# A change to a kernel

A Trainium2 kernel in raw Bass. Each change is traced through the code before it is run; then its result is given, and at the end why.

## The inputs

From the reference program:

~~~python
kernel_name = 'mk_early_fusion_d2_tok_img512_r4_1bf166'
~~~

The reference program's inputs, by name, type and shape:

~~~text
x: float32 [32, 3, 96, 96]
txt: float32 [32, 77, 128]
L0_tok_W_main: float32 [64, 768]
L0_tok_b_main: float32 [64]
L0_tok_W_sx: float32 [16, 768]
L0_tok_b_sx: float32 [16]
L0_tok_W_sy: float32 [16, 768]
L0_tok_b_sy: float32 [16]
L0_tok_ln_g: float32 [128]
L0_tok_ln_b: float32 [128]
L0_attn_qkv1_w: float32 [128, 384]
L0_attn_qkv2_w: float32 [128, 384]
L0_attn_proj_w: float32 [128, 128]
L0_attn_conv1_w: float32 [16, 6]
L0_attn_conv1_b: float32 [16]
L0_attn_conv2_w: float32 [4, 16]
L0_attn_conv2_b: float32 [4]
L0_attn_chain_logit: float32 []
L0_ffn_Wg: float32 [128, 8]
L0_ffn_W1: float32 [8, 128, 256]
L0_ffn_b1: float32 [8, 256]
L0_ffn_W2: float32 [8, 256, 128]
L0_ffn_b2: float32 [8, 128]
L1_attn_Wq: float32 [128, 128]
L1_attn_bq: float32 [128]
L1_attn_Wk: float32 [128, 128]
L1_attn_bk: float32 [128]
L1_attn_Wv: float32 [128, 128]
L1_attn_bv: float32 [128]
L1_attn_Wo: float32 [128, 128]
L1_attn_bo: float32 [128]
L1_attn_rel_k: float32 [137, 16]
L1_attn_rel_v: float32 [137, 16]
L1_ffn_router_w: float32 [128, 8]
L1_ffn_router_b: float32 [8]
L1_ffn_Wi: float32 [8, 128, 512]
L1_ffn_Wh: float32 [8, 128, 512]
L1_ffn_b: float32 [8, 512]
L1_ffn_Wo: float32 [8, 128, 128]
L1_ffn_bo: float32 [8, 128]
~~~

## The kernel

This version passes the check below. Parts that the changes do not touch are left out, as marked.

~~~python
from contextlib import ExitStack, contextmanager
import numpy as np
import concourse.bass as bass
from concourse import mybir
F32 = mybir.dt.float32
F16 = mybir.dt.float16
ALU = mybir.AluOpType
ACT = mybir.ActivationFunctionType
AX_X = mybir.AxisListType.X
B = 32
NT = 36
TX = 77
N = NT + TX
D = 128
H = 8
DK = D // H
LN_EPS = 1e-5
BANK = 512
HB = 4
class Steps:
    def __init__(self, engine, sem, loop=0, per=0):
        self.engine, self.sem, self.base, self.per, self.n = engine, sem, loop * per, per, 0
# ... lines 23 to 37 left out
    def sb(self, name, shape, dtype=F32):
        return self.ctx.enter_context(self.nc.sbuf_tensor(f"{self.name}_{name}", shape, dtype))
    def sem(self, name):
        self.sems.append(self.nc.alloc_semaphore(f"{self.name}_{name}"))
        return self.sems[-1]
    def block(self):
        return self.nc.Block()
# ... lines 45 to 72 left out
        bias = ph.sb("bias", [D, 1])
        gain = ph.sb("gain", [NT, D])
        shift = ph.sb("shift", [NT, D])
# ... lines 76 to 78 left out
        loads, txt_in, out_ready, tokT_ready, rows_ready = (ph.sem(s) for s in (
            "loads", "txt_in", "out_ready", "tokT_ready", "rows_ready"))
        var_ready, std_ready, stats_done, dve_step = (ph.sem(s) for s in (
            "var_ready", "std_ready", "stats_done", "dve_step"))
# ... lines 83 to 145 left out
        var_ready, std_ready, stats_done, dve_step, rows_ready, turned, moved = (ph.sem(s) for s in (
            "var_ready", "std_ready", "stats_done", "dve_step", "rows_ready", "turned", "moved"))
        with ph.block() as block:
            @block.vector
            def _(dve):
                steps = Steps(dve, dve_step)
                ln_statistics(dve, steps, h, N, t, var_ready, std_ready, stats_done)
                for b in range(B):
                    dve.tensor_scalar(hn[:, b, :], h[:, b, :], t["mean"][:, b:b + 1], t["rstd"][:, b:b + 1],
                                      ALU.subtract, ALU.mult).then_inc(rows_ready, 1)
            @block.tensor
            def _(pe):
                for b in range(B):
                    pe.wait_ge(rows_ready, b + 1)
                    tr = pe.transpose(ps[:, b // 4, (b % 4) * N:(b % 4 + 1) * N], hn[:, b, :], ident[0:N, 0:N])
                    if b % 4 == 3:
                        tr.then_inc(turned, 1)
            @block.scalar
            def _(act):
                act.wait_ge(var_ready, 1)
                act.activation(t["std"][:], t["var"][:], ACT.Sqrt, bias=eps[0:N]).then_inc(std_ready, 1)
                for k in range(B // 4):
                    act.wait_ge(turned, k + 1)
                    act.activation(hT[:, 4 * k:4 * k + 4, :], ps[:, k, 0:4 * N].rearrange("p (b n) -> p b n", n=N),
                                   ACT.Copy).then_inc(moved, 1)
                act.wait_ge(moved, B // 4)
def signal(engine, instruction, sem, count):
    instruction.then_inc(sem, 1)
    engine.wait_ge(sem, count)
def logic_attention(nc, h, hT, ps, ident, dram):
    W = H * N
# ... lines 177 to 181 left out
    HALVES = 2 * GROUPS
# ... lines 183 to 185 left out
    with Phase(nc, "la") as ph:
        sb = ph.sb
        w_m, w_n = sb("w_m", [D, 2, 128]), sb("w_n", [D, 2, 128])
        w_v, w_out = sb("w_v", [D, 2 * D]), sb("w_out", [D, D])
# ... lines 190 to 193 left out
        one, tiny, zero = (sb(n, [128, 1]) for n in ("one", "tiny", "zero"))
# ... lines 195 to 198 left out
        xT = sb("xT", [D, N])
# ... lines 200 to 202 left out
        V = sb("V", [N, 2, 2 * D])
        S = [sb(f"S{i}", [N, 2, W]) for i in (1, 2)]
        P = [sb(f"P{i}", [N, W]) for i in (1, 2)]
        PT = [sb(f"PT{i}", [N, W]) for i in (1, 2)]
        top, total, inv = sb("top", [N, 3 * H]), sb("total", [N, 3 * H]), sb("inv", [N, 3 * H])
# ... lines 208 to 216 left out
        ET, transport, chain = mixC, sb("transport", [N, D]), sb("chain", [N, 2, D])
        y, yT = sb("y", [N, D]), sb("yT", [D, N])
# ... lines 219 to 226 left out
        loads = [(w_m, "la_w_m"), (w_n, "la_w_n"), (w_v, "la_w_v"), (w_out, "la_w_out"), (n_mask, "la_n_mask"),
                 (key_hot, "la_key_hot"), (w1_rows, "la_w1_rows"), (g_hot, "la_g_hot"), (w2_rows, "la_w2_rows"),
                 (b1, "la_b1")]
        ALL_IN = 16 * (len(loads) + 2)
        def col(i):
            return slice(i * N, (i + 1) * N)
        def banks(bank, parts=N):
# ... lines 234 to 238 left out
        def by_head(tile):
            return tile.rearrange("p (h n) -> p h n", h=H)
# ... lines 241 to 245 left out
            def image(b, k, more, before):
                for t in range(HALVES):
                    pair_step(b, k, t)
                    beside(b, k, t, more, before)
                last_step(b)
# ... lines 251 to 262 left out
                    sp.dma_start(tile[:], dram[name]).then_inc(s["consts_in"], 16)
# ... lines 264 to 282 left out
                def split(b, k, i):
                    pool.wait_ge(s[f"S{i + 1}_ready"], b + 1)
                    signal(pool, copy(maps[0:N, 2 + i, 0, :], S[i][:, k, :]), s["pool_step"], 2 * b + i + 1)
                    pool.tensor_tensor(maps[0:N, 2 + i, 1, :], S[i][:, k, :], maps[0:N, 2 + i, 0, :],
                                       ALU.subtract).then_inc(map_ready[2 + i], 1)
# ... lines 288 to 316 left out
                def project(b):
                    if since(b, 1):
                        pe.wait_ge(s["Cr_out"], b)
                    for bank, w in ((X, w_m), (X + 1, w_n)):
                        for t in range(2):
                            mm = pe.matmul(ps[:, bank, col(t)], w[:, t, :], hT[:, b, :], start=True, stop=True)
                    mm.then_inc(s["mn_made"], 1)
# ... lines 324 to 575 left out
                def largest(x, i):
                    return dve.tensor_reduce(top[:, H * i:H * i + H], by_head(x), AX_X, ALU.max)
# ... lines 578 to 633 left out
                    dve.tensor_tensor(y[:], y[:], chain[:, k], ALU.add).then_inc(s["y_ready"], 1)
                def add_output(b):
                    dve.wait_ge(s["out_made"], b + 1)
                    dve.tensor_tensor(h[:, b, :], ps[0:N, Y, 256:256 + D], h[:, b, :], ALU.add).then_inc(s["added"], 1)
# ... lines 638 to 736 left out
def expert_choice(nc, h, hT, ps, ident, dram):
    E, F, TOP = 8, 256, 2 * N // 8
    HALF = B // 2
    Q = 4
    with Phase(nc, "ec") as ph:
        sb = ph.sb
# ... lines 743 to 747 left out
        peak, total, inv = sb("peak", [N, B]), sb("total", [N, B]), sb("inv", [N, B])
        rows = sb("rows", [128, 2, N])
# ... lines 750 to 757 left out
        with ph.block() as block:
            @block.sync
            def _(sp):
                for tile, name in ((w_gate, "ec_w_gate"), (w1, "ec_w1"), (b1, "ec_b1"), (w2, "ec_w2"), (b2, "ec_b2")):
                    sp.dma_start(tile[:], dram[name]).then_inc(s["consts_in"], 16)
            @block.tensor
            def _(pe):
# ... lines 765 to 784 left out
                with pe.Fori(0, B // Q) as g:
                    def second(e):
                        pe.wait_ge(s["hid_ready"], 2 * E * g + 2 * e + 2)
                        pe.wait_ge(s["added"], 8 + E * g + e - 1)
                        for i in range(Q):
                            for c in range(2):
                                mm = pe.matmul(ps[0:N, 6 + e % 2, i * D:(i + 1) * D], hid[:, e % 2, c, i * N:(i + 1) * N],
# ... lines 792 to 804 left out
            def _(act):
                act.wait_ge(s["shifted"], 1)
                act.activation(gate[:], gate[:], ACT.Exp).then_inc(s["raised"], 1)
                with act.Fori(0, B // Q) as g:
                    for e in range(E):
                        for c in range(2):
# ... lines 811 to 813 left out
                            act.activation(hid[:, e % 2, c, :], ps[:, 2 + (2 * e + c) % 4, 0:Q * N], ACT.Gelu,
                                           bias=b1[:, e, c:c + 1]).then_inc(s["hid_ready"], 1)
            @block.vector
            def _(dve):
                steps = Steps(dve, s["dve_step"])
                steps.done(dve.memset(ones[:], 1.0))
                dve.wait_ge(s["scores_made"], 1)
                scores = ps[0:N, 0, 0:B * E].rearrange("p (b e) -> p b e", e=E)
                steps.done(dve.tensor_reduce(peak[:], scores, AX_X, ALU.max))
                dve.tensor_tensor(gate[:], scores, peak[:].unsqueeze(2).broadcast_to(wide), ALU.subtract).then_inc(s["shifted"], 1)
                dve.wait_ge(s["raised"], 1)
                steps.done(dve.tensor_reduce(total[:], gate[:], AX_X, ALU.add))
                steps.done(dve.reciprocal(inv[:], total[:]))
                dve.tensor_tensor(gate[:], gate[:], inv[:].unsqueeze(2).broadcast_to(wide), ALU.mult).then_inc(s["gate_ready"], 1)
# ... lines 828 to 844 left out
                dve.tensor_tensor(rows[:], rows[:], above[:], ALU.mult).then_inc(s["chosen"], 1)
                dve.wait_ge(s["turned_back"], 1)
                steps.done(dve.tensor_copy(gate[:], ps[0:N, 0, 0:B * E].rearrange("p (b e) -> p b e", e=E)))
                for j in range(8):
                    dve.wait_ge(s["bias_made"], j + 1)
                    part = h[:, Q * j:Q * j + Q, :]
                    signal(dve, dve.tensor_tensor(part, ps[0:N, 1 + j % 4, :].rearrange("p (b d) -> p b d", d=D), part,
                                                  ALU.add), s["added"], j + 1)
                with dve.Fori(0, B // Q) as g:
                    for e in range(E):
                        dve.wait_ge(s["out_made"], E * g + e + 1)
                        for i in range(Q):
                            row = h[:, g * Q + i, :]
                            one = dve.scalar_tensor_tensor(row, ps[0:N, 6 + e % 2, i * D:(i + 1) * D], gate[:, g * Q + i, e:e + 1],
                                                           row, ALU.mult, ALU.add)
                        signal(dve, one, s["added"], 8 + E * g + e + 1)
# ... lines 861 to 1116 stand in the diff
    PASSES = ((0, 0), (0, 1), (1, 0))
    m_dram = nc.dram_tensor("ls_masks", (T * E * K, N), F32, kind="Internal").ap()
    w_dram = nc.dram_tensor("ls_weights", (T * E * K, N), F32, kind="Internal").ap()
    with Phase(nc, "lr") as ph:
        sb = ph.sb
        w_route, b_route, order = sb("w_route", [D, E]), sb("b_route", [N, E]), sb("order", [N, E])
        logit, pick = sb("logit", [N, T, E]), sb("pick", [N, T, E])
        best, late = sb("best", [N, K, T]), sb("late", [N, T])
        ratio, weight = sb("ratio", [N, T]), sb("weight", [N, K, T])
        mask, wmask = sb("mask", [N, T, E, K]), sb("wmask", [N, T, E, K])
        turned = sb("turned", [128, 2, 4, N])
        names = "consts_in logits_made gap_ready ratio_ready masks_ready turned_made turned_ready stored dve_step".split()
        s = {n: ph.sem(n) for n in names}
        wide = [N, T, E]
        with ph.block() as block:
            @block.sync
            def _(sp):
                sp.dma_start(w_route[:], dram["ls_w_route"]).then_inc(s["consts_in"], 16)
                sp.dma_start(b_route[:], dram["ls_b_route"].partition_broadcast(N)).then_inc(s["consts_in"], 16)
                sp.dma_start(order[:], dram["ls_order"].partition_broadcast(N)).then_inc(s["consts_in"], 16)
                for i, out in enumerate((m_dram, w_dram)):
                    sp.wait_ge(s["turned_ready"], i + 1)
                    sp.dma_start(out.rearrange("(k p) n -> p k n", p=128), turned[:, i]).then_inc(s["stored"], 16)
                sp.wait_ge(s["stored"], 32)
            @block.tensor
            def _(pe):
                pe.wait_ge(s["consts_in"], 48)
                for b in range(T):
                    mm = pe.matmul(ps[0:N, 0, b * E:(b + 1) * E], hT[:, b, :], w_route[:], start=True, stop=True)
                mm.then_inc(s["logits_made"], 1)
                for i, m in enumerate((mask, wmask)):
                    pe.wait_ge(s["masks_ready"], i + 1)
                    for k in range(4):
                        tr = pe.transpose(ps[:, 1 + i, k * N:(k + 1) * N], m[:, 8 * k:8 * k + 8].rearrange("p t e k -> p (t e k)"),
                                          ident[0:N, 0:N])
                    tr.then_inc(s["turned_made"], 1)
            @block.scalar
            def _(act):
                act.wait_ge(s["gap_ready"], 1)
                act.activation(ratio[:], ratio[:], ACT.Exp).then_inc(s["ratio_ready"], 1)
                for i in range(2):
                    act.wait_ge(s["turned_made"], i + 1)
                    act.activation(turned[:, i], ps[:, 1 + i, 0:4 * N].rearrange("p (k n) -> p k n", k=4), ACT.Copy).then_inc(s["turned_ready"], 1)
            @block.vector
            def _(dve):
                steps = Steps(dve, s["dve_step"])
# ... lines 1163 to 1186 left out
        sb = ph.sb
        w_in, w_rec = sb("w_in", [D, E, 4, D]), sb("w_rec", [D, E, 4, D])
        bias = sb("bias", [D, E, 4])
        w_out, b_out = sb("w_out", [D, E, D]), sb("b_out", [E * K, D])
# ... lines 1191 to 1198 left out
        part, fresh, tc = sb("part", [D, C]), sb("fresh", [D, C]), sb("tc", [D, 2, C])
# ... lines 1200 to 1216 left out
                    sp.dma_start(tile[:], dram[name]).then_inc(s["consts_in"], 16)
# ... lines 1218 to 1264 left out
                def outputs(t, k):
                    pe.wait_ge(s["hc_ready"], E * t + E)
                    if since(t, 1):
                        pe.wait_ge(s["y_added"], t)
                    for e in range(E):
                        pe.matmul(ps[0:N, 7, 0:D], hc[:, e], w_out[:, e, :], start=(e == 0), stop=False)
                    pe.matmul(ps[0:N, 7, 0:D], w_row[:, k], b_out[:], start=False, stop=True).then_inc(s["y_made"], 1)
# ... lines 1272 to 1335 left out
                        signal(dve, dve.tensor_tensor(part[:], g[:, 1], cell[:, e], ALU.mult), s["dve_step"], n + 1)
                        signal(dve, dve.tensor_tensor(fresh[:], g[:, 0], g[:, 3], ALU.mult), s["dve_step"], n + 2)
# ... lines 1338 to 1354 left out
def build(nc, dram, out):
    with ExitStack() as ctx:
        def sb(name, shape):
            return ctx.enter_context(nc.sbuf_tensor(name, shape, F32))
        h = sb("h", [N, B, D])
        hT = sb("hT", [D, B, N])
        ident = sb("ident", [128, 128])
        eps = sb("eps", [128, 1])
        ps = ctx.enter_context(nc.psum_tensor("ps", [128, 8, BANK], F32))
# ... lines 1364 to 1367 left out
            def _(sp):
                sp.dma_start(ident[:], dram["ident"]).then_inc(const_in, 16)
                sp.wait_ge(const_in, 16)
            @block.vector
            def _(dve):
                dve.memset(eps[:], LN_EPS).then_inc(eps_set, 1)
                dve.wait_ge(eps_set, 1)
# ... lines 1375 to 1384 left out
        with nc.Block() as block:
            @block.sync
            def _(sp):
                sp.dma_start(out.rearrange("b t d -> t b d"), h[:]).then_inc(out_done, 16)
                sp.wait_ge(out_done, 16)
def host_layout(a):
    P = {}
# ... lines 1392 to 1403 left out
    for half in range(2):
# ... lines 1405 to 1419 left out
    stack = lambda *w: np.stack([m.reshape(D, 2, 4, DK) for m in w], axis=3).reshape(D, 2, 128)
# ... lines 1421 to 1437 left out
    P["ec_w2"] = a["L0_ffn_W2"].reshape(8, 2, 128, D).transpose(2, 0, 1, 3)
    b2 = np.zeros((16, 8, 16, D), np.float32)
    b2[np.arange(16), :, np.arange(16), :] = a["L0_ffn_b2"]
    P["ec_b2"] = b2.reshape(128, 16, D)
    for n, w in (("q", "Wq"), ("k", "Wk"), ("v", "Wv"), ("out", "Wo")):
        P["ra_w_" + n] = a["L1_attn_" + w]
    P["ra_b_q"], P["ra_b_k"] = a["L1_attn_bq"].reshape(D, 1), a["L1_attn_bk"].reshape(D, 1)
    P["ra_b_v"], P["ra_b_out"] = a["L1_attn_bv"], a["L1_attn_bo"]
# ... lines 1446 to 1455 stand in the diff
    for n, w in (("in", "Wi"), ("rec", "Wh")):
        P["ls_w_" + n] = a["L1_ffn_" + w].reshape(8, D, 4, D)[:, :, gate].transpose(1, 0, 2, 3)
    P["ls_bias"] = a["L1_ffn_b"].reshape(8, 4, D)[:, gate].transpose(2, 0, 1)
    P["ls_w_out"] = a["L1_ffn_Wo"].transpose(1, 0, 2)
    P["ls_b_out"] = np.repeat(a["L1_ffn_bo"], 2, axis=0)
    return {k: np.ascontiguousarray(v) for k, v in P.items()}
def kernel(**inputs):
    import concourse.bacc as bacc
# ... lines 1464 to 1466 left out
    dram = {k: nc.dram_tensor("in_" + k, v.shape, F32, kind="ExternalInput").ap() for k, v in arrays.items()}
# ... lines 1468 to 1471 left out
~~~

## The check

Each version is built for the chip and then run in the instruction-level simulator with its race detector on. The run must end, and the outputs must be finite and agree with the reference within bounds. A version can fail by a data race, a semaphore race, a deadlock, NaN or inf, wrong values, a read of memory that it has not written, or a refusal by the build. The simulator fills memory that was never written with NaN and refuses most reads of bytes that still belong to an earlier tile.

## Change 1, to the kernel above

~~~diff
--- before.py
+++ after.py
@@ -861,256 +861,293 @@
 def relative_attention(nc, h, hT, ps, ident, dram):
     J = 2 * N - 1
     W = H * N
-    SCALE = D ** -0.5
-    r_dram = nc.dram_tensor("ra_shift_scores", (B, N, H * J), F32, kind="Internal").ap()
-    e_dram = nc.dram_tensor("ra_shift_probs", (2, N, H * J), F32, kind="Internal").ap()
-    def skewed(dram_ap, i):
-        return bass.AP(dram_ap.tensor, i * (N * H * J) + N - 1, [[H * J - 1, N], [J, H], [1, N]])
-    with Phase(nc, "ra") as outer:
-        scores = outer.sb("scores", [N, B, W])
-        V = outer.sb("V", [N, B, D])
-        with Phase(nc, "rp") as ph:
-            sb = ph.sb
-            w_q, w_k, w_v = sb("w_q", [D, D]), sb("w_k", [D, D]), sb("w_v", [D, D])
-            b_q, b_k, b_v = sb("b_q", [D, 1]), sb("b_k", [D, 1]), sb("b_v", [N, D])
-            rel_k, head_mask = sb("rel_k", [D, J]), sb("head_mask", [D, H])
-            b_out = sb("b_out", [N, D])
-            xT, qT, kT = sb("xT", [D, N]), sb("qT", [D, N]), sb("kT", [D, N])
-            q_head = sb("q_head", [D, H, N])
-            shift = sb("shift", [N, 2, 4, 2 * J])
-            names = ("consts_in xT_ready q_made k_made qT_ready kT_ready q_head_ready V_ready scores_made "
-                     "scores_ready shift_made shift_dve shift_act shift_out0 shift_out1 bias_added").split()
-            s = {n: ph.sem(n) for n in names}
-            shift_out = (s["shift_out0"], s["shift_out1"])
-            loads = [(w_q, "ra_w_q"), (w_k, "ra_w_k"), (w_v, "ra_w_v"), (b_q, "ra_b_q"), (b_k, "ra_b_k"),
-                     (rel_k, "ra_rel_k"), (head_mask, "ra_head_mask")]
-            rows = [(b_v, "ra_b_v"), (b_out, "ra_b_out")]
-            ALL_IN = 16 * (len(loads) + len(rows))
-            with ph.block() as block:
-                @block.sync
-                def _(sp):
-                    for tile, name in loads:
-                        sp.dma_start(tile[:], dram[name]).then_inc(s["consts_in"], 16)
-                    for tile, name in rows:
-                        sp.dma_start(tile[:], dram[name].partition_broadcast(N)).then_inc(s["consts_in"], 16)
-                    for k in range(2):
-                        sp.wait_ge(shift_out[k], 16 * (B // 2))
-                @block.gpsimd
-                def _(pool):
-                    pool.wait_ge(s["consts_in"], ALL_IN)
-                    pool.tensor_tensor(h[:], h[:], b_out[:].unsqueeze(1).broadcast_to([N, B, D]), ALU.add).then_inc(s["bias_added"], 1)
-                    pool.tensor_copy(xT[:], hT[:, 0, :]).then_inc(s["xT_ready"], 1)
-                    with pool.Fori(1, B) as b:
-                        pool.wait_ge(s["q_made"], b)
-                        pool.tensor_copy(xT[:], hT[:, b, :]).then_inc(s["xT_ready"], 1)
-                @block.tensor
-                def _(pe):
-                    def image(b, first):
-                        if not first:
-                            pe.wait_ge(s["kT_ready"], b)
-                            pe.wait_ge(s["V_ready"], b)
-                        pe.matmul(ps[:, 7, 0:N], w_k[:], hT[:, b, :], start=True, stop=True).then_inc(s["k_made"], 1)
-                        pe.matmul(ps[:, 0, 0:N], w_q[:], hT[:, b, :], start=True, stop=True)
-                        pe.wait_ge(s["xT_ready"], b + 1)
-                        pe.matmul(ps[0:N, 0, 128:128 + D], xT[:], w_v[:], start=True, stop=True).then_inc(s["q_made"], 1)
-                        pe.wait_ge(s["kT_ready"], b + 1)
-                        pe.wait_ge(s["q_head_ready"], b + 1)
-                        if not first:
-                            pe.wait_ge(s["scores_ready"], b)
-                        for hd in range(H):
-                            mm = pe.matmul(ps[0:N, 1 + hd // HB, hd % HB * N:(hd % HB + 1) * N], q_head[:, hd, :], kT[:],
-                                           start=True, stop=True)
-                        mm.then_inc(s["scores_made"], 1)
-                        if not first:
-                            pe.wait_ge(s["shift_dve"], b)
-                            pe.wait_ge(s["shift_act"], b)
-                        for hd in range(H):
-                            mm = pe.matmul(ps[0:N, 3 + hd // 2, hd % 2 * J:(hd % 2 + 1) * J], q_head[:, hd, :], rel_k[:],
-                                           start=True, stop=True)
-                            if hd % 4 == 3:
-                                mm.then_inc(s["shift_made"], 1)
-                    pe.wait_ge(s["consts_in"], ALL_IN)
-                    image(0, True)
-                    with pe.Fori(1, B) as b:
-                        image(b, False)
-                @block.scalar
-                def _(act):
-                    def image(b, k, early):
-                        act.wait_ge(s["k_made"], b + 1)
-                        if not early or k:
-                            act.wait_ge(s["shift_made"], 2 * b)
-                        act.activation(kT[:], ps[:, 7, 0:N], ACT.Identity, bias=b_k[:]).then_inc(s["kT_ready"], 1)
-                        act.wait_ge(s["scores_made"], b + 1)
-                        act.activation(scores[:, b, :].rearrange("p (k c) -> p k c", k=2), ps[0:N, 1:3, 0:HB * N],
-                                       ACT.Copy).then_inc(s["scores_ready"], 1)
-                        act.wait_ge(s["shift_made"], 2 * b + 2)
-                        if not early:
-                            act.wait_ge(shift_out[k], 8 * b - 8 * k)
-                        act.activation(shift[:, k, 2:4, :], ps[0:N, 5:7, 0:2 * J], ACT.Copy).then_inc(s["shift_act"], 1)
-                        act.wait_ge(s["shift_dve"], b + 1)
-                        act.wait_ge(s["shift_act"], b + 1)
-                        act.dma_start(r_dram[b, :, :], shift[:, k].rearrange("p a c -> p (a c)")).then_inc(shift_out[k], 16)
-                    act.wait_ge(s["consts_in"], ALL_IN)
-                    image(0, 0, True)
-                    image(1, 1, True)
-                    with act.Fori(2, B - 1, 2) as b:
-                        image(b, 0, False)
-                        image(b + 1, 1, False)
-                @block.vector
-                def _(dve):
-                    def image(b, k, early):
-                        dve.wait_ge(s["q_made"], b + 1)
-                        signal(dve, dve.tensor_scalar(qT[:], ps[:, 0, 0:N], b_q[:], SCALE, ALU.add, ALU.mult), s["qT_ready"], b + 1)
-                        if not early or k:
-                            dve.wait_ge(s["shift_made"], 2 * b)
-                        dve.tensor_tensor(q_head[:], qT[:].unsqueeze(1).broadcast_to([D, H, N]),
-                                          head_mask[:].unsqueeze(2).broadcast_to([D, H, N]), ALU.mult).then_inc(s["q_head_ready"], 1)
-                        dve.tensor_tensor(V[:, b, :], ps[0:N, 0, 128:128 + D], b_v[:], ALU.add).then_inc(s["V_ready"], 1)
-                        dve.wait_ge(s["shift_made"], 2 * b + 1)
-                        if not early:
-                            dve.wait_ge(shift_out[k], 8 * b - 8 * k)
-                        dve.tensor_copy(shift[:, k, 0:2, :], ps[0:N, 3:5, 0:2 * J]).then_inc(s["shift_dve"], 1)
-                    dve.wait_ge(s["consts_in"], ALL_IN)
-                    image(0, 0, True)
-                    image(1, 1, True)
-                    with dve.Fori(2, B - 1, 2) as b:
-                        image(b, 0, False)
-                        image(b + 1, 1, False)
-        with Phase(nc, "rv") as ph:
-            sb = ph.sb
-            w_out, rel_v = sb("w_out", [D, D]), sb("rel_v", [N, 2, DK])
-            zero = hT[0:N].rearrange("p b n -> p (b n)")[:, 0:H * J]
-            bent = sb("bent", [N, 2, W])
-            z = sb("z", [N, W])
-            E = sb("E", [N, 2, W])
-            Ej = sb("Ej", [N, 2, H * J])
-            top, total, inv = sb("top", [N, H]), sb("total", [N, H]), sb("inv", [N, 2, H])
-            ET, EjT = sb("ET", [N, W]), sb("EjT", [N, 2, W])
-            y, yT = sb("y", [N, D]), sb("yT", [D, N])
-            names = ("consts_in zeroed bent_in0 bent_in1 summed shifted raised inv_ready E_out0 E_out1 Ej_in0 Ej_in1 "
-                     "ET_made ET_ready EjT_made0 EjT_made1 EjT_ready0 EjT_ready1 y_made y_ready yT_made yT_ready out_made "
-                     "added zero_set dve_step").split()
-            s = {n: ph.sem(n) for n in names}
-            bent_in, E_out, Ej_in = ([s[f"{n}{k}"] for k in range(2)] for n in ("bent_in", "E_out", "Ej_in"))
-            def lagged(engine, front, back):
-                front(0, 0, True)
-                front(1, 1, True)
-                back(0, 0, True)
-                front(2, 0, False)
-                back(1, 1, True)
-                with engine.Fori(3, B - 4, 2) as b:
-                    front(b, 1, False)
-                    back(b - 1, 0, False)
-                    front(b + 1, 0, False)
-                    back(b, 1, False)
-                for b in (B - 3, B - 2, B - 1):
-                    front(b, b % 2, False)
-                    back(b - 1, 1 - b % 2, False)
-                back(B - 1, 1, False)
-            def turn(b, k):
-                return 8 * b - 8 * k + 16
-            with ph.block() as block:
-                @block.sync
-                def _(sp):
-                    sp.dma_start(w_out[:], dram["ra_w_out"]).then_inc(s["consts_in"], 16)
-                    sp.dma_start(rel_v[:], dram["ra_rel_v"]).then_inc(s["consts_in"], 16)
-                    sp.wait_ge(s["zero_set"], 1)
-                    for k in range(2):
-                        sp.dma_start(e_dram[k, :, :], zero).then_inc(s["zeroed"], 16)
-                    sp.wait_ge(s["zeroed"], 32)
-                    def store_and_reload(b, k, early):
-                        sp.wait_ge(s["raised"], b + 1)
-                        if not early:
-                            sp.wait_ge(Ej_in[k], turn(b, k) - 16)
-                        sp.dma_start(skewed(e_dram, k), E[:, k, :].rearrange("p (h n) -> p h n", h=H)).then_inc(E_out[k], 16)
-                        sp.wait_ge(E_out[k], turn(b, k))
-                        if not early:
-                            sp.wait_ge(s["EjT_made1"], b - 1)
-                        sp.dma_start(Ej[:, k, :], e_dram[k, :, :]).then_inc(Ej_in[k], 16)
-                    for b in range(B):
-                        store_and_reload(b, b % 2, b < 2)
-                @block.tensor
-                def _(pe):
-                    pe.wait_ge(s["consts_in"], 32)
-                    def image(b, k, first):
-                        pe.wait_ge(s["raised"], b + 1)
-                        for hd in range(H):
-                            tr = pe.transpose(ps[0:N, hd // HB, hd % HB * N:(hd % HB + 1) * N], E[:, k, hd * N:(hd + 1) * N],
-                                              ident[0:N, 0:N])
-                        tr.then_inc(s["ET_made"], 1)
-                        pe.wait_ge(Ej_in[k], turn(b, k))
-                        for c, lo, hi in ((0, 0, N), (1, N, J)):
-                            for hd in range(H):
-                                tr = pe.transpose(ps[0:hi - lo, 3 + 2 * c + hd // HB, hd % HB * N:(hd % HB + 1) * N],
-                                                  Ej[:, k, hd * J + lo:hd * J + hi], ident[0:N, 0:N])
-                            tr.then_inc(s[f"EjT_made{c}"], 1)
-                        pe.wait_ge(s["ET_ready"], b + 1)
-                        pe.wait_ge(s["EjT_ready0"], b + 1)
-                        pe.wait_ge(s["EjT_ready1"], b + 1)
-                        for hd in range(H):
-                            out = ps[0:N, 2, hd * DK:(hd + 1) * DK]
-                            c = slice(hd * N, (hd + 1) * N)
-                            pe.matmul(out, ET[:, c], V[:, b, hd * DK:(hd + 1) * DK], start=True, stop=False)
-                            pe.matmul(out, EjT[:, 0, c], rel_v[:, 0, :], start=False, stop=False)
-                            mm = pe.matmul(out, EjT[0:J - N, 1, c], rel_v[0:J - N, 1, :], start=False, stop=True)
-                        mm.then_inc(s["y_made"], 1)
-                        pe.wait_ge(s["y_ready"], b + 1)
-                        pe.transpose(ps[0:D, 7, 0:N], y[:], ident[0:N, 0:N]).then_inc(s["yT_made"], 1)
-                        pe.wait_ge(s["yT_ready"], b + 1)
-                        pe.matmul(ps[0:N, 7, 128:128 + D], yT[:], w_out[:], start=True, stop=True).then_inc(s["out_made"], 1)
-                    image(0, 0, True)
-                    image(1, 1, False)
-                    with pe.Fori(2, B - 1, 2) as b:
-                        image(b, 0, False)
-                        image(b + 1, 1, False)
-                @block.scalar
-                def _(act):
-                    def load_bent(b, k):
-                        act.dma_start(bent[:, k, :].rearrange("p (h n) -> p h n", h=H), skewed(r_dram, b)).then_inc(bent_in[k], 16)
-                    def front(b, k, early):
+    SCALE_COLS = 2
+    G4 = -(-N // 4)
+    CHUNK = 8
+    CHUNKS = -(-N // CHUNK)
+    HALVES = ((0, 16), (16, G4))
+    Q4 = 4
+    with Phase(nc, "ra") as ph:
+        sb = ph.sb
+        weights = sb("weights", [N, H, B, N])
+        q_room = sb("q_room", [128, 2 * B * N])
+        k_room = sb("k_room", [128, 4 * G4 * B])
+        V = sb("V", [N, B, D])
+        w_q, w_k, w_v, w_out = (sb(n, [D, D]) for n in ("w_q", "w_k", "w_v", "w_out"))
+        b_q, b_k, b_v, b_out = sb("b_q", [D, 1]), sb("b_k", [D, 1]), sb("b_v", [N, D]), sb("b_out", [N, D])
+        rel_k, q_scale, q_bias = sb("rel_k", [D, J]), sb("q_scale", [D, 2]), sb("q_bias", [D, 2])
+        half_mask = sb("half_mask", [D, 2])
+        top, total, inv = sb("top", [N, 2, H]), sb("total", [N, 2, H]), sb("inv", [N, 2, H])
+        q = q_room[:].rearrange("p (t b n) -> p t b n", t=2, b=B)
+        kT = k_room[:, 0:B * N].rearrange("p (b n) -> p b n", b=B)
+        z = hT[0:N].rearrange("p b n -> p (b n)").rearrange("p (i w) -> p i w", i=4)
+        Y2_AT, SEL_AT = N * DK, N * DK + 16 * H * B
+        rel_v = q_room[0:N, 0:Y2_AT].rearrange("p (q d) -> p q d", d=DK)
+        y2 = q_room[:, Y2_AT:SEL_AT].rearrange("p (g x) -> p g x", g=16)
+        pick = q_room[:, SEL_AT:SEL_AT + H * D].rearrange("p (h c) -> p h c", h=H)
+        y2T = k_room[:].rearrange("p (q b) -> p q b", b=B)
+        yT = hT[:].rearrange("p b n -> p (b n)").rearrange("p (i w) -> p i w", i=8)
+        names = ("consts_in tables_in bias_set bias_added q_made kv_made q_ready kv_ready far_made far_act far_dve scores_made top_step "
+                 "shifted raised sum_step inv_ready normed turned weights_ready y2_made y2_act y2_dve pick_made pick_act "
+                 "pick_dve near_made yT_half yT_ready out_made added").split()
+        s = {n: ph.sem(n) for n in names}
+        loads = [(w_q, "ra_w_q"), (w_k, "ra_w_k"), (w_v, "ra_w_v"), (w_out, "ra_w_out"), (b_q, "ra_b_q"), (b_k, "ra_b_k"),
+                 (rel_k, "ra_rel_k"), (q_scale, "ra_q_scale"), (half_mask, "ra_half_mask")]
+        rows = [(b_v, "ra_b_v"), (b_out, "ra_b_out")]
+        ALL_IN = 16 * (len(loads) + len(rows))
+        def queries(u):
+            return range(CHUNK * u, min(CHUNK * u + CHUNK, N))
+        def by_bank(x):
+            return x.rearrange("p (k c) -> p k c", k=2)
+        def by_head(x):
+            return x.rearrange("p (h n) -> p h n", h=H)
+        with ph.block() as block:
+            @block.sync
+            def _(sp):
+                for tile, name in loads:
+                    sp.dma_start(tile[:], dram[name]).then_inc(s["consts_in"], 16)
+                for tile, name in rows:
+                    sp.dma_start(tile[:], dram[name].partition_broadcast(N)).then_inc(s["consts_in"], 16)
+                sp.wait_ge(s["scores_made"], B)
+                sp.dma_start(rel_v, dram["ra_rel_v"]).then_inc(s["tables_in"], 16)
+                sp.dma_start(pick, dram["ra_pick"]).then_inc(s["tables_in"], 16)
+            @block.gpsimd
+            def _(pool):
+                pool.wait_ge(s["consts_in"], ALL_IN)
+                pool.tensor_tensor(h[:], h[:], b_out[:].unsqueeze(1).broadcast_to([N, B, D]), ALU.add).then_inc(s["bias_added"], 1)
+                for b in range(B):
+                    pool.wait_ge(s["inv_ready"], b + 1)
+                    zb = by_head(z[:, b % 4])
+                    pool.tensor_tensor(zb, zb, inv[:, b % 2].unsqueeze(2).broadcast_to([N, H, N]), ALU.mult).then_inc(s["normed"], 1)
+            @block.tensor
+            def _(pe):
+                def project(c):
+                    if c >= 2:
+                        pe.wait_ge(s["q_ready"], c - 1)
+                        pe.wait_ge(s["kv_ready"], c - 1)
+                    bank, images = 3 * (c % 2), hT[:, Q4 * c:Q4 * c + Q4, :].rearrange("p b n -> p (b n)")
+                    pe.matmul(ps[:, bank, 0:Q4 * N], w_q[:], images, start=True, stop=True).then_inc(s["q_made"], 1)
+                    pe.matmul(ps[:, bank + 1, 0:Q4 * N], w_k[:], images, start=True, stop=True)
+                    for i in range(Q4):
+                        mm = pe.matmul(ps[0:N, bank + 2, i * D:(i + 1) * D], hT[:, Q4 * c + i, :], w_v[:], start=True, stop=True)
+                    mm.then_inc(s["kv_made"], 1)
+                def far_scores(u):
+                    if u >= 2:
+                        pe.wait_ge(s["far_act"], u - 1)
+                        pe.wait_ge(s["far_dve"], u - 1)
+                    for i, at in enumerate(queries(u)):
+                        for j in range(4):
+                            rows4 = slice(32 * j, 32 * j + 32)
+                            mm = pe.matmul(ps[0:N, 4 * (u % 2) + j, i * 64:(i + 1) * 64], rel_k[rows4, N - 1 - at:J - at],
+                                           q[rows4, :, :, at], start=True, stop=True)
+                    mm.then_inc(s["far_made"], 1)
+                def scores(b):
+                    if b >= 1:
+                        pe.wait_ge(s["shifted"], b)
+                    for t in range(2):
+                        for j in range(4):
+                            rows4 = slice(32 * j, 32 * j + 32)
+                            pe.matmul(ps[0:N, j, t * N:(t + 1) * N], q[rows4, t, b, :], kT[rows4, b, :],
+                                      start=(t == 0), stop=False, skip_group_check=True)
+                    for t in range(2):
+                        for j in range(4):
+                            mm = pe.matmul(ps[0:N, j, t * N:(t + 1) * N], weights[:, 2 * j + t, b, :], ident[0:N, 0:N],
+                                           start=False, stop=True, skip_group_check=True)
+                    mm.then_inc(s["scores_made"], 1)
+                def turn(b):
+                    pe.wait_ge(s["normed"], b + 1)
+                    if b >= 2:
+                        pe.wait_ge(s["weights_ready"], b - 1)
+                    for hd in range(H):
+                        tr = pe.transpose(ps[0:N, 4 + 2 * (b % 2) + hd // HB, hd % HB * N:(hd % HB + 1) * N],
+                                          z[:, b % 4, hd * N:(hd + 1) * N], ident[0:N, 0:N])
+                    tr.then_inc(s["turned"], 1)
+                def far_values(v):
+                    if v >= 4:
+                        pe.wait_ge(s["y2_dve"] if v % 2 else s["y2_act"], (v - 4) // 2 + 1)
+                    for g in range(2 * v, min(2 * v + 2, G4)):
+                        for r in range(4):
+                            at = 4 * g + r
+                            if at < N:
+                                mm = pe.matmul(ps[32 * r:32 * r + DK, v % 4, g % 2 * 256:(g % 2 + 1) * 256], rel_v[:, at, :],
+                                               weights[:].rearrange("k h b n -> k (h b) n")[:, :, at], start=True, stop=True)
+                    mm.then_inc(s["y2_made"], 1)
+                def place(c):
+                    lo, hi = HALVES[c]
+                    pe.wait_ge(s["y2_act"], (4, 8)[c])
+                    pe.wait_ge(s["y2_dve"], (4, 7)[c])
+                    if c == 1:
+                        pe.wait_ge(s["pick_act"], 1)
+                        pe.wait_ge(s["pick_dve"], 1)
+                    for hd in range(H):
+                        for r in range(4):
+                            n = len(range(4 * lo + r, min(4 * hi, N), 4))
+                            mm = pe.matmul(ps[:, 4 + r, 0:n * B], pick[32 * r:32 * r + DK, hd, :],
+                                           y2[32 * r:32 * r + DK, 0:n, hd * B:(hd + 1) * B], start=(hd == 0), stop=(hd == H - 1))
+                    mm.then_inc(s["pick_made"], 1)
+                def near_values(c):
+                    if c >= 2:
+                        pe.wait_ge(s["yT_ready"], c - 1)
+                    bank = 3 * (c % 2)
+                    for i in range(Q4):
+                        b = Q4 * c + i
+                        for t in range(2):
+                            for j in range(4):
+                                mm = pe.matmul(ps[32 * j:32 * j + 32, bank + t, i * N:(i + 1) * N], V[:, b, 32 * j:32 * j + 32],
+                                               weights[:, 2 * j + t, b, :], start=True, stop=True)
+                    mm.then_inc(s["near_made"], 1)
+                def outputs(c):
+                    pe.wait_ge(s["yT_ready"], c + 1)
+                    if c >= 2:
+                        pe.wait_ge(s["added"], c - 1)
+                    for i in range(Q4):
+                        mm = pe.matmul(ps[0:N, 3 * (c % 2) + 2, i * D:(i + 1) * D], yT[:, c % 2, i * N:(i + 1) * N], w_out[:],
+                                       start=True, stop=True)
+                    mm.then_inc(s["out_made"], 1)
+                pe.wait_ge(s["consts_in"], ALL_IN)
+                for c in range(B // Q4):
+                    project(c)
+                pe.wait_ge(s["q_ready"], B // Q4)
+                pe.wait_ge(s["kv_ready"], B // Q4)
+                for u in range(CHUNKS):
+                    far_scores(u)
+                pe.wait_ge(s["far_act"], CHUNKS)
+                pe.wait_ge(s["far_dve"], CHUNKS)
+                for b in range(B + 2):
+                    if b < B:
+                        scores(b)
+                    if b >= 2:
+                        turn(b - 2)
+                pe.wait_ge(s["weights_ready"], B)
+                pe.wait_ge(s["tables_in"], 32)
+                for v in range(8):
+                    far_values(v)
+                place(0)
+                for v in range(8, 15):
+                    far_values(v)
+                place(1)
+                pe.wait_ge(s["pick_act"], 2)
+                pe.wait_ge(s["pick_dve"], 2)
+                near_values(0)
+                for c in range(B // Q4):
+                    if c + 1 < B // Q4:
+                        near_values(c + 1)
+                    outputs(c)
+            def far_out(u, half):
+                n = len(queries(u))
+                x = ps[0:N, 4 * (u % 2) + 2 * half:4 * (u % 2) + 2 * half + 2, 0:n * 64].rearrange("p k (i x) -> p k x i", i=n)
+                to = weights[:, 4 * half:4 * half + 4].rearrange("k (j t) b n -> k j (t b) n", j=2)[:, :, :, CHUNK * u:CHUNK * u + n]
+                return to, x
+            def far_values_out(v):
+                n = len(range(2 * v, min(2 * v + 2, G4)))
+                lo = 2 * v % 16
+                return y2[:, lo:lo + n, :], ps[:, v % 4, 0:n * 256].rearrange("p (g x) -> p g x", g=n)
+            def placed(c, r):
+                lo, hi = HALVES[c]
+                at = range(4 * lo + r, min(4 * hi, N), 4)
+                return y2T[:, at[0]:at[-1] + 1:4, :], ps[:, 4 + r, 0:len(at) * B].rearrange("p (g b) -> p g b", b=B)
+            @block.scalar
+            def _(act):
+                act.wait_ge(s["consts_in"], ALL_IN)
+                act.wait_ge(s["bias_set"], 1)
+                for c in range(B // Q4):
+                    act.wait_ge(s["q_made"], c + 1)
+                    for t in range(2):
+                        a = act.activation(q[:, t, Q4 * c:Q4 * c + Q4, :].rearrange("p b n -> p (b n)"), ps[:, 3 * (c % 2), 0:Q4 * N],
+                                           ACT.Identity, bias=q_bias[:, t:t + 1], scale=q_scale[:, t:t + 1])
+                    a.then_inc(s["q_ready"], 1)
+                for u in range(CHUNKS):
+                    act.wait_ge(s["far_made"], u + 1)
+                    act.activation(*far_out(u, 0), ACT.Copy).then_inc(s["far_act"], 1)
+                for b in range(B + 2):
+                    if b < B:
                         act.wait_ge(s["shifted"], b + 1)
-                        if not early:
-                            act.wait_ge(s["ET_made"], b - 1)
-                            act.wait_ge(E_out[k], turn(b, k) - 16)
-                        act.activation(E[:, k, :], z[:], ACT.Exp).then_inc(s["raised"], 1)
-                        if not isinstance(b, int) or b + 2 < B:
-                            load_bent(b + 2, k)
-                    def back(b, k, early):
-                        act.wait_ge(s["ET_made"], b + 1)
-                        act.activation(ET[:].rearrange("p (k c) -> p k c", k=2), ps[0:N, 0:2, 0:HB * N], ACT.Copy).then_inc(s["ET_ready"], 1)
-                        act.wait_ge(s["EjT_made1"], b + 1)
-                        act.activation(EjT[0:J - N, 1, :].rearrange("p (k c) -> p k c", k=2), ps[0:J - N, 5:7, 0:HB * N],
-                                       ACT.Copy).then_inc(s["EjT_ready1"], 1)
-                        act.wait_ge(s["yT_made"], b + 1)
-                        act.activation(yT[:], ps[0:D, 7, 0:N], ACT.Copy).then_inc(s["yT_ready"], 1)
-                    load_bent(0, 0)
-                    load_bent(1, 1)
-                    lagged(act, front, back)
-                @block.vector
-                def _(dve):
-                    dve.memset(zero, 0.0).then_inc(s["zero_set"], 1)
-                    def front(b, k, early):
-                        def chain(i, instruction):
-                            signal(dve, instruction, s["dve_step"], 3 * b + i)
-                        z3 = z[:].rearrange("p (h n) -> p h n", h=H)
-                        dve.wait_ge(bent_in[k], turn(b, k))
-                        if not (early and k == 0):
-                            dve.wait_ge(s["raised"], b)
-                        signal(dve, dve.tensor_tensor(z[:], scores[:, b, :], bent[:, k, :], ALU.add), s["summed"], b + 1)
-                        chain(1, dve.tensor_reduce(top[:], z3, AX_X, ALU.max))
-                        dve.tensor_tensor(z3, z3, top[:].unsqueeze(2).broadcast_to([N, H, N]), ALU.subtract).then_inc(s["shifted"], 1)
-                        dve.wait_ge(s["raised"], b + 1)
-                        chain(2, dve.tensor_reduce(total[:], E[:, k, :].rearrange("p (h n) -> p h n", h=H), AX_X, ALU.add))
-                        chain(3, dve.reciprocal(inv[:, k, :], total[:]))
-                    def back(b, k, early):
-                        dve.wait_ge(s["EjT_made0"], b + 1)
-                        dve.tensor_copy(EjT[:, 0, :].rearrange("p (k c) -> p k c", k=2), ps[0:N, 3:5, 0:HB * N]).then_inc(s["EjT_ready0"], 1)
-                        dve.wait_ge(s["y_made"], b + 1)
-                        dve.tensor_tensor(y[:].rearrange("p (h d) -> p h d", h=H), ps[0:N, 2, 0:D].rearrange("p (h d) -> p h d", h=H),
-                                          inv[:, k, :].unsqueeze(2).broadcast_to([N, H, DK]), ALU.mult).then_inc(s["y_ready"], 1)
-                        dve.wait_ge(s["out_made"], b + 1)
-                        signal(dve, dve.tensor_tensor(h[:, b, :], ps[0:N, 7, 128:128 + D], h[:, b, :], ALU.add), s["added"], b + 1)
-                    lagged(dve, front, back)
+                        act.activation(z[:, b % 4], z[:, b % 4], ACT.Exp).then_inc(s["raised"], 1)
+                    if b >= 2:
+                        act.wait_ge(s["turned"], b - 1)
+                        bank = 4 + 2 * (b % 2)
+                        act.activation(weights[:, :, b - 2, :].rearrange("k (c h) n -> k c h n", c=2),
+                                       ps[0:N, bank:bank + 2, 0:HB * N].rearrange("p c (h n) -> p c h n", h=HB),
+                                       ACT.Copy).then_inc(s["weights_ready"], 1)
+                for v in range(0, 15, 2):
+                    if v == 8:
+                        act.wait_ge(s["pick_made"], 1)
+                        for r in range(2):
+                            a = act.activation(*placed(0, r), ACT.Copy)
+                        a.then_inc(s["pick_act"], 1)
+                    act.wait_ge(s["y2_made"], v + 1)
+                    act.activation(*far_values_out(v), ACT.Copy).then_inc(s["y2_act"], 1)
+                act.wait_ge(s["pick_made"], 2)
+                for r in range(2):
+                    a = act.activation(*placed(1, r), ACT.Copy)
+                a.then_inc(s["pick_act"], 1)
+            @block.vector
+            def _(dve):
+                def largest(b):
+                    dve.wait_ge(s["scores_made"], b + 1)
+                    x = ps[0:N, 0:4, 0:2 * N].rearrange("p j (t n) -> p j t n", t=2)
+                    signal(dve, dve.tensor_reduce(top[:, b % 2].rearrange("p (j t) -> p j t", t=2), x, AX_X, ALU.max), s["top_step"], b + 1)
+                    if b >= 4:
+                        dve.wait_ge(s["turned"], b - 3)
+                    for j in (0,):
+                        dve.tensor_tensor(z[:, b % 4].rearrange("p (j t n) -> p j t n", j=4, t=2), x,
+                                          top[:, b % 2].rearrange("p (j t) -> p j t", t=2).unsqueeze(3).broadcast_to([N, 4, 2, N]),
+                                          ALU.subtract).then_inc(s["shifted"], 1)
+                def sums(b):
+                    dve.wait_ge(s["raised"], b + 1)
+                    signal(dve, dve.tensor_reduce(total[:, b % 2], by_head(z[:, b % 4]), AX_X, ALU.add), s["sum_step"], b + 1)
+                    if b >= 2:
+                        dve.wait_ge(s["normed"], b - 1)
+                    dve.reciprocal(inv[:, b % 2], total[:, b % 2]).then_inc(s["inv_ready"], 1)
+                def near_out(c):
+                    bank = 3 * (c % 2)
+                    x = [ps[:, bank + t, 0:Q4 * N].rearrange("p (b n) -> p b n", b=Q4) for t in range(2)]
+                    y = yT[:, c % 2].rearrange("p (b n) -> p b n", b=Q4)
+                    dve.wait_ge(s["near_made"], c + 1)
+                    if c >= 2:
+                        dve.wait_ge(s["out_made"], c - 1)
+                    far = y2T[:, 0:N, Q4 * c:Q4 * c + Q4].rearrange("p n b -> p b n")
+                    signal(dve, dve.scalar_tensor_tensor(y, x[0], half_mask[:, 0:1], far, ALU.mult, ALU.add), s["yT_half"], c + 1)
+                    dve.scalar_tensor_tensor(y, x[1], half_mask[:, 1:2], y, ALU.mult, ALU.add).then_inc(s["yT_ready"], 1)
+                def add(c):
+                    dve.wait_ge(s["out_made"], c + 1)
+                    part = h[:, Q4 * c:Q4 * c + Q4, :]
+                    dve.tensor_tensor(part, ps[0:N, 3 * (c % 2) + 2, :].rearrange("p (b d) -> p b d", d=D), part,
+                                      ALU.add).then_inc(s["added"], 1)
+                dve.wait_ge(s["consts_in"], ALL_IN)
+                dve.tensor_scalar(q_bias[:], q_scale[:], b_q[:], None, ALU.mult).then_inc(s["bias_set"], 1)
+                for c in range(B // Q4):
+                    bank = 3 * (c % 2)
+                    dve.wait_ge(s["kv_made"], c + 1)
+                    dve.tensor_scalar(kT[:, Q4 * c:Q4 * c + Q4, :].rearrange("p b n -> p (b n)"), ps[:, bank + 1, 0:Q4 * N], b_k[:], None, ALU.add)
+                    dve.tensor_tensor(V[:, Q4 * c:Q4 * c + Q4, :], ps[0:N, bank + 2, :].rearrange("p (b d) -> p b d", d=D),
+                                      b_v[:].unsqueeze(1).broadcast_to([N, Q4, D]), ALU.add).then_inc(s["kv_ready"], 1)
+                for u in range(CHUNKS):
+                    dve.wait_ge(s["far_made"], u + 1)
+                    dve.tensor_copy(*far_out(u, 1)).then_inc(s["far_dve"], 1)
+                for b in range(B + 1):
+                    if b < B:
+                        largest(b)
+                    if b >= 1:
+                        sums(b - 1)
+                for v in range(1, 15, 2):
+                    if v == 9:
+                        dve.wait_ge(s["pick_made"], 1)
+                        for r in range(2, 4):
+                            a = dve.tensor_copy(*placed(0, r))
+                        a.then_inc(s["pick_dve"], 1)
+                    dve.wait_ge(s["y2_made"], v + 1)
+                    dve.tensor_copy(*far_values_out(v)).then_inc(s["y2_dve"], 1)
+                dve.wait_ge(s["pick_made"], 2)
+                for r in range(2, 4):
+                    a = dve.tensor_copy(*placed(1, r))
+                a.then_inc(s["pick_dve"], 1)
+                dve.wait_ge(s["bias_added"], 1)
+                near_out(0)
+                for c in range(B // Q4):
+                    if c + 1 < B // Q4:
+                        near_out(c + 1)
+                    add(c)
 def lstm_experts(nc, h, hT, ps, ident, dram):
     E, K, T = 8, 2, B
     C = K * N
@@ -1446,10 +1483,15 @@
     far = a["L1_attn_rel_k"].shape[0] // 2
     place = np.clip(np.arange(2 * N - 1) - (N - 1), -far, far) + far
     P["ra_rel_k"] = np.tile(a["L1_attn_rel_k"][place].T, (H, 1))
-    rel_v = np.zeros((2 * N, DK), np.float32)
-    rel_v[:2 * N - 1] = a["L1_attn_rel_v"][place]
-    P["ra_rel_v"] = rel_v.reshape(2, N, DK).transpose(1, 0, 2)
-    P["ra_head_mask"] = (np.arange(D)[:, None] // DK == np.arange(H)).astype(np.float32)
+    k = np.arange(N)
+    P["ra_rel_v"] = a["L1_attn_rel_v"][np.clip(k[:, None] - k[None, :], -far, far) + far]
+    odd = np.arange(D) // DK % 2
+    P["ra_half_mask"] = np.stack([odd == 0, odd == 1], 1).astype(np.float32)
+    P["ra_q_scale"] = P["ra_half_mask"] * np.float32(D ** -0.5)
+    pick = np.zeros((4, 32, H, D), np.float32)
+    for hd in range(H):
+        pick[:, np.arange(DK), hd, hd * DK + np.arange(DK)] = 1.0
+    P["ra_pick"] = pick.reshape(128, H, D)
     P["ls_w_route"], P["ls_b_route"] = a["L1_ffn_router_w"], a["L1_ffn_router_b"]
     P["ls_order"] = np.arange(8, 0, -1).astype(np.float32)
     gate = [0, 1, 3, 2]
~~~

### Trace

1. The diff in order.
 - Body of `relative_attention`: phases `rp`/`rv`, both DRAM scratch tensors and the skewed DMAs go. One phase `ra` comes, with `weights`, `q_room`, `k_room`, `V`, views `z`/`yT` over `hT`, `rel_v`/`y2`/`pick` over `q_room`, and `y2T` over `k_room`.
 - sync: 11 loads, then two table loads.
 - gpsimd: output bias into `h`, normalisation of `z`.
 - tensor: `project`, `far_scores`, `scores`, `turn`, `far_values`, `place`, `near_values`, `outputs`, over all 8 banks.
 - scalar and vector: the matching drains.
 - Host: `ra_rel_v` becomes [113,113,16]; `ra_half_mask`, `ra_q_scale` and `ra_pick` are new; `ra_head_mask` goes.

2. Space in bytes per partition. Outer: `h` 16384, `hT` 14464, `ident` 512, `eps` 4, giving 31364. Phase: `weights` 8·32·113·4 = 115712, `q_room` 28928, `k_room` 4·29·32·4 = 14848, `V` 16384, four weights 2048, `b_q`/`b_k` 8, `b_v`/`b_out` 1024, `rel_k` 900, three [D,2] tiles 24, `top`/`total`/`inv` 192. Total 211432. The Trainium skill's SBUF page leaves about 208 KiB. About 1400 bytes remain, enough for 32-byte rounding of the small tiles.

3. Views. `z` is 4·904 = 3616 = 32·113 elements. In `q_room` (7232), `rel_v` ends at 1808, `y2` at 5904 and `pick` at 6928. `y2T` is 116·32 = 3712, exactly `k_room`. All are in bounds.

4. `project`: c=0 uses banks 0–2, c=1 banks 3–5. c=2 waits `q_ready`≥1 and `kv_ready`≥1; c=7 waits 6. `ALL_IN` = 16·11 = 176 matches nine loads plus two rows. `q_bias` is read only after `bias_set`. `q = q_scale*x + q_scale*b_q` keeps even heads in t=0 and odd heads in t=1, so head 2j+t uses rows 32j to 32j+31.

5. `far_scores`: slice `N - 1 - at:J - at` is 113 long; at=0 gives 112:225, at=112 gives 0:113. Do row tiles share a bank? Row tile j writes bank 4·(u%2)+j only, so no. u=2 waits both drains ≥1; u=14 has one query and waits 13. Scalar reads the first two banks of the set, vector the other two. Column order (t b) agrees with the `(j t) b n` view of `weights`.

6. `scores`: t=0 has start true and clears bank j's bits; t=1 with start false finds clear bits and overwrites columns 113–225. The identity matmuls then add `weights` transposed. Can t=1 join stale sums? The clearing covers the whole bank × quadrant, and t=0 covers all four quadrants with 113 outputs. That holds.

7. Softmax loop. `scores(b)` waits `shifted`≥b, so banks 0–3 are read out. `largest(4)` waits `turned`≥1, set by `turn(0)` on tensor's trip b=2. `turn(0)` needs `normed` 1, hence `inv_ready` 1, from `sums(0)` after `largest(1)`; that needs `scores(1)`, already issued. `turn(2)` needs `weights_ready`≥1, from scalar's trip b=2. Last: `turn(31)` on trip 33 needs `normed` 32 from `sums(31)` on vector's trip 32, and `weights_ready` 30. No cycle. Slots: `inv[b%2]` waits `normed`≥b-1; `z[b%4]` waits image b-4's transposes. The `weights` overwrite of image b-2 follows `turned`, itself after that image's scores.

8. Tables. sync waits `scores_made`≥32, after every read of `q` and `kT`, before `rel_v` and `pick` land. Tensor waits `tables_in`≥32. `rel_v[k,q]` carries the clipped offset k-q, as in the former skew.

9. `far_values`: v=4 waits `y2_act`≥1, v=5 `y2_dve`≥1, v=14 `y2_act`≥6, which is v=10. Four column tiles in one bank use disjoint quadrants, permitted. v=8 overwrites `y2` slots 0–1 after `pick_made`≥1; vector overwrites slots 2–3 at v=9 after the same wait. `place(1)` waits 8 and 7, exactly the even and odd counts.

10. Does `far_values_out` read unwritten PSUM? It reads `ps[:, v % 4, 0:n * 256]` on 128 partitions, while `far_values` writes only 16 per quadrant. Partitions 0–112 have 512 columns from `far_scores`. Partitions 113–127 of banks 0–3 received columns 0–451 from the printed layer norm's `ps[:, b // 4, ...]` transposes over all eight banks. Columns 452–511 there have no printed writer. Earlier phases have lines left out, so this is not settled. Whatever lies there goes to `y2` partitions 113–127, which `place` never reads: its last row tile is 96:112. No output depends on it, but a check at the copy itself could refuse it.

11. `place`: row tile r accumulates in bank 4+r over heads; n is 16 at c=0 and 13,12,12,12 at c=1. Scalar and vector write `y2T` queries r, r+4 and onwards, covering 0–112. `place(1)` waits both drains.

12. `near_values`: column tile j writes partitions 32j–32j+31 of banks 0,1 or 3,4 after `pick_act`/`pick_dve`≥2. c=2 waits `yT_ready`≥1. `near_out` takes one PSUM tensor per instruction, and `signal` orders its second half. `near_out(2)` waits `out_made`≥1. `outputs(2)` waits `added`≥1. Tensor and vector alternate without a cycle.

13. Phase end. The last `add(7)` increments `added` to 8 and no line waits on it; the removed code used `signal`. Is `h` settled for the next phase? That depends on whether the block's closing barrier drains vector, which the printed lines and the skill do not state. The pool's bias add to `h` is closed by `dve.wait_ge(s["bias_added"], 1)`.

14. Weighing. No certain fault appears in values, slots, space or waits. The riskiest new access is the 128-partition drain of step 10; `pick[32 * r:32 * r + DK, hd, :]` keeps its surplus rows out of every result. A refusal of that read is the main remaining way to fail, then the unwaited final add. The forecast is a pass, with moderate confidence.

Verdict before the run: it passes the check (chance of passing: 57 in 100).

### Result

The version read memory that it had not written, or went out of bounds.

~~~text
RuntimeError: Attempt to read data for psum tensor ps (id: 1) accessed memory that's partially uninitialized
~~~

## Trying a fix

Step 10 found it: the message's `ps` is the source in `far_values_out`, and "partially uninitialized" likely names the corner left unsettled there. The repair must drain only rows `place` needs; bounding both operands at 112 partitions does so without filler writes.

~~~diff
--- before.py
+++ after.py
@@ -1042,5 +1042,5 @@
                 n = len(range(2 * v, min(2 * v + 2, G4)))
                 lo = 2 * v % 16
-                return y2[:, lo:lo + n, :], ps[:, v % 4, 0:n * 256].rearrange("p (g x) -> p g x", g=n)
+                return y2[0:96 + DK, lo:lo + n, :], ps[0:96 + DK, v % 4, 0:n * 256].rearrange("p (g x) -> p g x", g=n)
             def placed(c, r):
                 lo, hi = HALVES[c]
~~~

Partitions 0–111 of banks 0–3 were written over all 512 columns by `far_scores`, so the drain meets only written words, the gaps between the 16-row strips included. `place` ends at partition 112, so no operand is lost. Counts, waits and space stay as they were. The remaining risk is a fault that the stopped run hid, chiefly the last `add`, which nothing inside the block waits for. A pass is the likelier result. Chance of passing: 77 in 100.

The patched version passed the check.

The run bears out that the corner was the refused read; the try's "likely" rested on left-out earlier phases. "must drain only rows `place` needs" is false: writing the corner first would serve too, and partitions 16–31, 48–63 and 80–95 are still drained though `place` skips them. The patch cures the read by ending it at written rows, adds no order and gives up nothing; it was not run on a chip.

## Why change 1 failed

The rule is the check's own: it fails most reads of memory that the version has not written, this drain's among them, used or not. The removed code kept to it by draining what it had filled, as with `ps[0:J - N, 5:7, 0:HB * N]` after transposes into `ps[0:hi - lo, ...]`.

On a chip (not run) only surplus rows of `y2` would hold leftovers. `place` reads `32 * r:32 * r + DK`, so results are unaffected: only the checker objects.

The trace in hindsight. Step 10 reached the exact bytes. Step 14 named that read the main remaining way to fail, but set `pick[32 * r:32 * r + DK, hd, :]` against it and forecast a pass, which was false. That line only shows that no output uses the rows; the check fails the read itself. The assumption left untested was that something earlier had filled the corner. The printed code points the other way: in banks 0–3 before that drain, each printed full-height write that comes near those columns stops before column 452 (`0:Q4 * N` in `project`, `(b % 4 + 1) * N` in the layer norm), while the writes that reach column 511 name `0:N` or, in `far_values`, strips of 16 partitions. That should have ranked the refusal above a pass.

The space total of step 2, the drain counts of step 9 and the `place` sizes of step 11 recount correctly. Step 13's unwaited `add(7)` is unchanged in the patched version, so it is not a fault that this check reports; the chip side remains not run.

To carry over. Where a drain reads more of PSUM than the matmuls before it wrote, find an earlier writer for every partition and column of that read; unused results do not excuse it before a checker that tracks written bytes.
